# A change to a kernel

A Trainium2 kernel in raw Bass. Each change is traced through the code before it is run; then its result is given, and at the end why.

## The kernel

This version passes the check below. Parts that the changes do not touch are left out, as marked.

~~~python
from contextlib import ExitStack
import concourse.bass as bass
from concourse import mybir
F32 = mybir.dt.float32
F32R = mybir.dt.float32r
U32 = mybir.dt.uint32
ALU = mybir.AluOpType
ACT = mybir.ActivationFunctionType
AX = mybir.AxisListType
P = 128
HEAD = 4
EPS = 1e-5
GROUPS, PER_GROUP = 4, 4
TOP_GROUPS, TOP_K = 2, 4
ROUTED_SCALE = 2.5
SHARED = 2
BLOCK = 512
TILES = BLOCK // P
NEAR_ZERO = 2.0 ** -24
def macaron_kernel(nc, x, Wqkv_w, Wqkv_b, gn_w, gn_b, out_w, out_b, router_w, bias,
                   gate_w, up_w, down_w, sh_gate_w, sh_up_w, sh_down_w, out):
    BATCH, SEQ, D = x.shape
    E = router_w.shape[0]
    UNITS = SHARED + E
    PAIR = 2 * UNITS
    BT = SEQ // P
    NBLK = BATCH * SEQ // BLOCK
# ... lines 28 to 39 stand in the diff
    ATT_OPS = 20
    assert D == P and BT * P == SEQ and NBLK == 2 * BATCH and E == GROUPS * PER_GROUP
    x_v = x.rearrange("b (p j) d -> b p j d", j=BT)
    out_v = out.rearrange("b (p h j) d -> b h p j d", h=2, j=TILES)
    ctx = ExitStack()
    with ctx:
        def sb(name, shape, dt=F32):
            return ctx.enter_context(nc.sbuf_tensor(name, shape, dt))
        def pb(name):
            return ctx.enter_context(nc.psum_tensor(name, [P, 512], F32))
        def sem(name):
            return ctx.enter_context(nc.semaphore(name))
        X = sb("X", [P, BATCH * BT, P])
# ... lines 53 to 58 stand in the diff
        SU = sb("SU", [P, SUS, BLOCK])
        A = sb("A", [P, SLOTS, BLOCK])
        A_hi = sb("A_hi", [P, SLOTS, BLOCK], F32R)
        A_lo = sb("A_lo", [P, SLOTS, BLOCK], F32R)
        CB = sb("CB", [P, E, BLOCK])
# ... lines 64 to 88 left out
        masked = sb("masked", [P, TILES, E])
        top8 = sb("top8", [P, TILES, 8])
        idx8 = sb("idx8", [P, TILES, 8], U32)
        hot = sb("hot", [P, TILES, E, TOP_K])
        emask = sb("emask", [P, TILES, E])
# ... lines 94 to 111 stand in the diff
        Wv_in = sb("Wv_in", [P, P])
        Wo_in = sb("Wo_in", [P, P])
        WkT = sb("WkT", [P, P])
        WvT = sb("WvT", [P, P])
        WoT = sb("WoT", [P, P])
        bk = sb("bk", [P, 1])
        bvb = sb("bvb", [P, P])
        bob = sb("bob", [P, P])
        gw = sb("gw", [P, 1])
        gb = sb("gb", [P, 1])
# ... lines 122 to 127 left out
        XA = sb("XA", [P, BT, P + 1])
        XAT = sb("XAT", [P, BT, P])
# ... lines 130 to 132 left out
        P1 = sb("P1", [P, P])
# ... lines 134 to 136 left out
        Mf = sb("Mf", [P, P])
# ... lines 138 to 148 left out
        gsc1 = sb("gsc1", [P, 1])
        gms = sb("gms", [P, 1])
        gsh = sb("gsh", [P, 1])
# ... lines 152 to 159 stand in the diff
        prepP = pb("prepP")
        backP = pb("backP")
        attP = pb("attP")
        combT = nc.dram_tensor("combT", [STEPS, E, BLOCK], F32, kind="Internal").ap()
        x_first, x_rest = sem("x_first"), sem("x_rest")
        w_in = [sem(f"w_in{i}") for i in range(1 + E // ESEM)]
        router_in, small_in = sem("router_in"), sem("small_in")
        const_seq = sem("const_seq")
        w_hi_done, w_lo_done = sem("w_hi_done"), sem("w_lo_done")
        setup_psum, setup_sb = sem("setup_psum"), sem("setup_sb")
        gate_done, up_done, down_done = sem("gate_done"), sem("up_done"), sem("down_done")
        silu_done, mul_done = sem("silu_done"), sem("mul_done")
        weighted, pool_weighted = sem("weighted"), sem("pool_weighted")
        high_done, low_done = sem("high_done"), sem("low_done")
# ... lines 174 to 184 stand in the diff
        att_pe = sem("att_pe")
        att_act = sem("att_act")
        xa_ready = sem("xa_ready")
        attended = sem("attended")
# ... lines 189 to 196 left out
        def _(sp):
# ... lines 198 to 206 left out
            for g in range(E // ESEM):
                for i, w in enumerate((gate_w, up_w, down_w)):
                    sp.dma_start(W_in[:, SHARED + g * ESEM:SHARED + (g + 1) * ESEM, i, :],
                                 w[g * ESEM:(g + 1) * ESEM].rearrange("e k m -> k e m")
                                 ).then_inc(w_in[1 + g], 16)
                if g == 0:
# ... lines 213 to 229 stand in the diff
                dst = out_v[bass.ds(blk // 2, 1), bass.ds(blk % 2, 1)]
                sp.dma_start(dst.rearrange("b h p j d -> (b h p) j d"),
                             X[:, bass.ds(blk * TILES, TILES), :]).then_inc(stored, 16)
            spread_weights(0, True)
            with sp.Fori(1, NBLK + 1) as t:
# ... lines 235 to 241 left out
        def _(pool):
            def split_low(unit):
                pool.wait_ge(w_hi_done, unit + 1)
                pool.tensor_tensor(W_lo[:, unit, :, :], W_in[:, unit, :, :],
                                   W_hi[:, unit, :, :].bitcast(F32),
                                   ALU.subtract).then_inc(w_lo_done, 1)
            def split_activations(n, slot):
                pool.wait_ge(high_done, n + 1)
                pool.tensor_tensor(A_lo[:, slot, :], A[:, slot, :], A_hi[:, slot, :].bitcast(F32),
                                   ALU.subtract).then_inc(low_done, 1)
            def step_rstd(t):
                pool.wait_ge(stats_seq, 4 * (t + 1))
                pool.tensor_tensor(rstd[:, :], vareps[:, :], half[:, 0:TILES],
# ... lines 255 to 260 stand in the diff
            pool.wait_ge(const_seq, 3)
            pool.affine_select(out=ident[:, :], in_=ident[:, :], compare_op=ALU.not_equal, fill=1.0,
                               base=0, pattern=[[-1, P]], channel_multiplier=1).then_inc(const_seq, 1)
            step_rstd(0)
            pool.memset(before[:, :, :, :], 1.0).then_inc(const_seq, 1)
            pool.memset(XA[:, :, :], 1.0).then_inc(const_seq, 1)
# ... lines 267 to 275 left out
            pool.affine_select(out=heads, in_=heads, compare_op=ALU.is_ge, fill=0.0, base=0,
                               pattern=[[-HEAD, P // HEAD], [0, HEAD]],
                               channel_multiplier=1).then_inc(const_seq, 1)
            pool.wait_ge(const_seq, 11)
            pool.affine_select(out=heads, in_=heads, compare_op=ALU.is_ge, fill=0.0, base=HEAD - 1,
                               pattern=[[HEAD, P // HEAD], [0, HEAD]],
                               channel_multiplier=-1).then_inc(const_seq, 1)
            def pair(p, first, attention, last):
# ... lines 284 to 318 stand in the diff
        @block.tensor
        def _(pe):
            def product(dst, hi_w, lo_w, hi_x, lo_x, start, stop):
                pe.matmul(dst, hi_w, hi_x, start=start, stop=False)
                pe.matmul(dst, lo_w, hi_x, start=False, stop=False)
                return pe.matmul(dst, hi_w, lo_x, start=False, stop=stop)
            def down(n, u, t):
# ... lines 326 to 329 left out
                product(yP[:, :], W_hi[:, w, 2, :], W_lo[:, w, 2, :], A_hi[:, u % SLOTS, :],
                        A_lo[:, u % SLOTS, :], w == 0, w == UNITS - 1).then_inc(down_done, 1)
            def transpose_back(t):
                pe.wait_ge(y_copied, t + 1)
                for j in range(TILES):
# ... lines 335 to 414 stand in the diff
                    if u < PAIR:
                        if first and u < UNITS:
                            pe.wait_ge(w_lo_done, u + 1)
                        if w == 0:
                            pe.wait_ge(xt_lo_ready, t0 + s + 1)
                        for i, (dst, done, left) in enumerate(((gateP[u % 2], gate_done, silu_done),
                                                               (upP[u % 2], up_done, mul_done))):
                            if not (first and u < 2):
                                pe.wait_ge(left, n + u - 1)
                            product(dst[:, :], W_hi[:, w, i, :], W_lo[:, w, i, :], XT_hi[:, s, :],
# ... lines 425 to 439 stand in the diff
                        attention_stage(u, p - ATT0)
            pe.wait_ge(const_seq, IDENT_AT)
# ... lines 442 to 458 stand in the diff
        def _(act):
            def split_high(unit):
                if unit == 0:
                    act.wait_ge(w_in[0], 48)
                if unit >= SHARED and (unit - SHARED) % ESEM == 0:
                    act.wait_ge(w_in[1 + (unit - SHARED) // ESEM], 48)
                act.copy(W_hi[:, unit, :, :], W_in[:, unit, :, :]).then_inc(w_hi_done, 1)
# ... lines 466 to 481 stand in the diff
            def copy_weights(t):
# ... lines 483 to 511 stand in the diff
                n, t0 = PAIR * p, 2 * p
                for u in range(PAIR + (LAG + 1 if last else 0)):
                    w, s = u % UNITS, u // UNITS
                    if w == LAG and not (first and s == 0):
                        copy_y(t0 + s - 1)
                    if u < PAIR:
                        act.wait_ge(gate_done, n + u + 1)
# ... lines 519 to 526 stand in the diff
                            act.wait_ge(mul_done, n + v + 1)
                        else:
                            act.wait_ge(*weighted_by(t0 + v // UNITS, v % UNITS))
# ... lines 530 to 541 stand in the diff
                        if w == 17:
# ... lines 543 to 576 stand in the diff
        def _(dve):
            def merge_stats(seq, base, halves, nmean_out, var_out, tmp):
                dve.wait_ge(seq, base + 1)
                dve.tensor_tensor(tmp[:, 0, :], halves[:, :, 1], halves[:, :, 4], ALU.add)
# ... lines 581 to 588 left out
                dve.tensor_tensor(var_out, tmp[:, 3, :], tmp[:, 4, :], ALU.add).then_inc(seq, 1)
            def stats(t, blk):
                for j in range(TILES):
                    ins = dve.bn_stats(bst[:, j, :], X[:, bass.ds(blk * TILES + j, 1), :]
# ... lines 593 to 603 stand in the diff
                if part == 0:
                    dve.wait_ge(logits_done, t + 1)
                    flat = prepP[:, 0:TILES * E]
# ... lines 607 to 677 left out
                if part == 7:
# ... lines 679 to 684 left out
                    dve.tensor_reduce(wsum[:, :], wsel[:, :, :], AX.X, ALU.add).then_inc(norm_seq, 1)
                    dve.wait_ge(norm_seq, 3 * t + 1)
                    dve.tensor_scalar(wsum[:, :], wsum[:, :], 1e-20, None, ALU.add).then_inc(norm_seq, 1)
                    dve.wait_ge(norm_seq, 3 * t + 2)
# ... lines 689 to 695 stand in the diff
                xb = X[:, bass.ds(blk * TILES, TILES), :].rearrange("p j d -> p (j d)")
                dve.scalar_tensor_tensor(xb, backP[:, :], 0.5, xb, ALU.mult,
# ... lines 698 to 721 stand in the diff
                                             ALU.mult, ALU.add)
                    dve.scalar_tensor_tensor(rv[:, :], bvb[:, :], float(SEQ), attP[:, P:2 * P],
# ... lines 724 to 730 stand in the diff
                    dve.wait_ge(att_seq, v + 9)
                    dve.tensor_tensor(Mm[:, :], Mf[:, :], blk1[:, :], ALU.mult).then_inc(att_seq, 1)
                if u == 25:
                    dve.wait_ge(att_pe, 12 * b + 7)
                    dve.wait_ge(att_act, 6 * b + 5)
# ... lines 736 to 742 stand in the diff
                    dve.tensor_copy(gmean[:, :], attP[:, 2 * P:2 * P + 1])
                    dve.tensor_tensor(dev[:, :], chmean[:, :], attP[:, 2 * P:2 * P + 1],
                                      ALU.subtract).then_inc(att_seq, 1)
# ... lines 746 to 756 stand in the diff
                    dve.tensor_tensor(gms[:, :], gmean[:, :], gsc1[:, :], ALU.mult)
                    dve.tensor_scalar(ATs[:, :], AT[:, 0:P], gsc1[:, :], None, ALU.mult).then_inc(att_seq, 1)
                    dve.wait_ge(att_seq, v + 17)
                    dve.tensor_tensor(gsh[:, :], gb[:, :], gms[:, :], ALU.subtract).then_inc(att_seq, 1)
                    dve.wait_ge(att_seq, v + 18)
                    dve.scalar_tensor_tensor(z1[:, :], AT[:, P:P + 1], gsc1[:, :], gsh[:, :],
# ... lines 763 to 792 stand in the diff
                                  ALU.mult).then_inc(weighted, 1)
            def pair(p, first, attention, last):
                n, t0 = PAIR * p, 2 * p
                for u in range(PAIR):
                    w, s = u % UNITS, u // UNITS
                    if w in (13, 14) and not (last and s == 1):
                        dve.wait_ge(route_seq, ROUTE_OPS * (t0 + s + 1) + (21 if w == 13 else 22))
                    if not (first and u == 0):
                        weight(p, u - 1, first)
                    dve.wait_ge(silu_done, n + u + 1)
                    dve.wait_ge(up_done, n + u + 1)
                    if w < SHARED:
                        if not (first and u < SLOTS):
                            dve.wait_ge(low_done, n + u + 1 - SLOTS)
                        dst = A[:, u % SLOTS, :]
                    else:
                        if (w - SUS) in POOL_WEIGHTED:
# ... lines 810 to 816 stand in the diff
                        if w == 0:
                            if first and s == 0:
                                dve.wait_ge(x_rest, 16 * BATCH)
# ... lines 820 to 848 stand in the diff
            residual(STEPS - 1, NBLK - 1)
_INS = ["L0_attn_x", "L0_attn_Wqkv_w", "L0_attn_Wqkv_b", "L0_attn_gn_w", "L0_attn_gn_b",
        "L0_attn_out_w", "L0_attn_out_b", "L0_ffn_router_w", "L0_ffn_bias", "L0_ffn_gate_w",
# ... lines 852 to 871 left out
~~~

## The check

Each version is built for the chip and then run in the instruction-level simulator with its race detector on. The run must end, and the outputs must be finite and agree with the reference within bounds. A version can fail by a data race, a semaphore race, a deadlock, NaN or inf, wrong values, a read of memory that it has not written, or a refusal by the build. The simulator fills memory that was never written with NaN and refuses most reads of bytes that still belong to an earlier tile.

## Change 1, to the kernel above

~~~diff
--- before.py
+++ after.py
@@ -28,12 +28,14 @@
     STEPS = 2 * NBLK
     PAIRS = STEPS // 2
     LAST = PAIRS - 1
-    ATT0, ATT1 = 1, BATCH + 1
+    ATT0, ATT1 = 2, BATCH + 2
     LAG = 4
     SUS = 3
     SLOTS = 4
     POOL_WEIGHTED = (9, 11, 13, 15)
     ESEM = 4
+    CSEM = 2
+    AHEAD = 8
     ROUTE_OPS = 27
     IDENT_AT = 4
     CONSTS = 12
@@ -53,6 +55,7 @@
         W_in = sb("W_in", [P, UNITS, 3, P])
         W_hi = sb("W_hi", [P, UNITS, 3, P], F32R)
         W_lo = sb("W_lo", [P, UNITS, 3, P], F32R)
+        XT = sb("XT", [P, BLOCK])
         XT_hi = sb("XT_hi", [P, 2, BLOCK], F32R)
         XT_lo = sb("XT_lo", [P, 2, BLOCK], F32R)
         S = sb("S", [P, 2, BLOCK])
@@ -94,18 +97,18 @@
         wsel = sb("wsel", [P, TILES, E])
         wsum = sb("wsum", [P, TILES])
         wrec = sb("wrec", [P, TILES])
-        comb = sb("comb", [P, TILES, E])
-        CT = sb("CT", [E, BLOCK])
+        comb = sb("comb", [P, P])
+        CT = sb("CT", [E * TILES, P])
         ones = sb("ones", [P, P])
         ident = sb("ident", [P, P])
+        warm = sb("warm", [P, 1])
         half = sb("half", [P, BT])
         before = sb("before", [P, TILES, GROUPS, GROUPS])
         enum = sb("enum", [P, TILES, E, TOP_K])
         blk1 = sb("blk1", [P, P])
         blkm = sb("blkm", [P, P])
         R_in = sb("R_in", [E, P])
-        RT_hi = sb("RT_hi", [P, E], F32R)
-        RT_lo = sb("RT_lo", [P, E], F32R)
+        RT = sb("RT", [P, E])
         ebias = sb("ebias", [P, TILES, E])
         Wq = sb("Wq", [P, P + 1])
         Wk_in = sb("Wk_in", [P, P])
@@ -152,8 +155,8 @@
         z1 = sb("z1", [P, 1])
         zb = sb("zb", [P, P])
         ATs = sb("ATs", [P, P])
-        Bm = sb("Bm", [P, P])
-        brow = sb("brow", [P, P])
+        Bm = P1
+        brow = Mf
         gateP = [pb("gateP0"), pb("gateP1")]
         upP = [pb("upP0"), pb("upP1")]
         yP = pb("yP")
@@ -174,11 +177,12 @@
         y_copied, y_back, x_updated = sem("y_copied"), sem("y_back"), sem("x_updated")
         stats_seq, rstd_ready, xn_ready = sem("stats_seq"), sem("rstd_ready"), sem("xn_ready")
         xt_done, xt_hi_ready, xt_lo_ready = sem("xt_done"), sem("xt_hi_ready"), sem("xt_lo_ready")
+        xt_ready = sem("xt_ready")
         logits_done, silu_route, route_seq = sem("logits_done"), sem("silu_route"), sem("route_seq")
         norm_seq = sem("norm_seq")
         z_ready, row_added = sem("z_ready"), sem("row_added")
         ct_done, ct_ready, ct_stored = sem("ct_done"), sem("ct_ready"), sem("ct_stored")
-        cb_in = [sem(f"cb_in{i}") for i in range(E // ESEM)]
+        cb_in = [sem(f"cb_in{i}") for i in range(E // CSEM)]
         stored = sem("stored")
         att_seq = sem("att_seq")
         att_pow = sem("att_pow")
@@ -213,17 +217,28 @@
                     sp.dma_start(X[:, TILES:BT, :], x_v[0][:, TILES:BT, :]).then_inc(x_rest, 16)
             for b in range(1, BATCH):
                 sp.dma_start(X[:, b * BT:(b + 1) * BT, :], x_v[b]).then_inc(x_rest, 16)
+            for dst, src in ((Wq[:, 0:P], Wqkv_w[0:P]),
+                             (Wq[:, P:P + 1], Wqkv_b[0:P].unsqueeze(1)),
+                             (Wk_in[:, :], Wqkv_w[P:2 * P]),
+                             (Wv_in[:, :], Wqkv_w[2 * P:3 * P]),
+                             (Wo_in[:, :], out_w),
+                             (bk[:, :], Wqkv_b[P:2 * P].unsqueeze(1)),
+                             (gw[:, :], gn_w.unsqueeze(1)),
+                             (gb[:, :], gn_b.unsqueeze(1)),
+                             (bvb[:, :], Wqkv_b[2 * P:3 * P].unsqueeze(0).broadcast_to([P, P])),
+                             (bob[:, :], out_b.unsqueeze(0).broadcast_to([P, P]))):
+                sp.dma_start(dst, src).then_inc(small_in, 16)
             def spread_weights(t, first):
                 sp.wait_ge(ct_ready, t + 1)
-                sp.dma_start(combT[bass.ds(t, 1)].rearrange("o e n -> (o e) n"),
+                sp.dma_start(combT[bass.ds(t, 1)].rearrange("o e (j p) -> (o e j) p", p=P),
                              CT[:, :]).then_inc(ct_stored, 16)
                 sp.wait_ge(ct_stored, 16 * (t + 1))
-                for g in range(E // ESEM):
+                for g in range(E // CSEM):
                     if not first:
-                        sp.wait_ge(high_done, UNITS * (t - 1) + SHARED + (g + 1) * ESEM)
-                    src = combT[bass.ds(t, 1), g * ESEM:(g + 1) * ESEM, :]
-                    sp.dma_start(CB[:, g * ESEM:(g + 1) * ESEM, :],
-                                 src.broadcast_to([P, ESEM, BLOCK])).then_inc(cb_in[g], 16)
+                        sp.wait_ge(high_done, UNITS * (t - 1) + SHARED + (g + 1) * CSEM)
+                    src = combT[bass.ds(t, 1), g * CSEM:(g + 1) * CSEM, :]
+                    sp.dma_start(CB[:, g * CSEM:(g + 1) * CSEM, :],
+                                 src.broadcast_to([P, CSEM, BLOCK])).then_inc(cb_in[g], 16)
             def store(t):
                 sp.wait_ge(x_updated, t + 1)
                 blk = t - NBLK
@@ -255,6 +270,10 @@
                                    ALU.pow).then_inc(rstd_ready, 1)
                 pool.wait_ge(rstd_ready, 2 * t + 1)
                 pool.tensor_tensor(shift[:, :], nmean[:, :], rstd[:, :], ALU.mult).then_inc(rstd_ready, 1)
+            def next_low(t, q):
+                pool.wait_ge(xt_hi_ready, t + 1)
+                pool.tensor_tensor(XT_lo[:, q, :], XT[:, :], XT_hi[:, q, :].bitcast(F32),
+                                   ALU.subtract).then_inc(xt_lo_ready, 1)
             pool.memset(ident[:, :], 0.0).then_inc(const_seq, 1)
             pool.memset(half[:, :], -0.5).then_inc(const_seq, 1)
             pool.memset(ones[:, :], 1.0).then_inc(const_seq, 1)
@@ -284,35 +303,40 @@
                 n = PAIR * p
                 for u in range(PAIR):
                     w, s = u % UNITS, u // UNITS
-                    if first and u + LAG < UNITS:
-                        split_low(u + LAG)
+                    if first and u + AHEAD < UNITS:
+                        split_low(u + AHEAD)
                     if w in POOL_WEIGHTED:
                         pool.wait_ge(mul_done, n + u + 1)
                         pool.wait_ge(low_done, n + u + 1 - SLOTS)
-                        pool.wait_ge(cb_in[(w - SHARED) // ESEM], 16 * (2 * p + s + 1))
+                        pool.wait_ge(cb_in[(w - SHARED) // CSEM], 16 * (2 * p + s + 1))
                         pool.tensor_tensor(A[:, u % SLOTS, :], SU[:, u % SUS, :], CB[:, w - SHARED, :],
                                            ALU.mult).then_inc(pool_weighted, 1)
                     if w == 1 and not (last and s == 1):
                         step_rstd(2 * p + s + 1)
-                    if attention and u == 10:
+                    if w == 7 and not (last and s == 1):
+                        next_low(2 * p + s + 1, (s + 1) % 2)
+                    if attention and u == 5:
                         pool.wait_ge(att_seq, ATT_OPS * (p - ATT0) + 4)
                         pool.tensor_tensor(arstd[:, :], avar[:, :], half[:, :],
                                            ALU.pow).then_inc(att_pow, 1)
                         pool.wait_ge(att_pow, 3 * (p - ATT0) + 1)
                         pool.tensor_tensor(ashift[:, :], anmean[:, :], arstd[:, :],
                                            ALU.mult).then_inc(att_pow, 1)
-                    if attention and u == 28:
+                    if attention and u == 30:
                         pool.wait_ge(att_seq, ATT_OPS * (p - ATT0) + 15)
                         pool.tensor_tensor(grstd[:, :], gvar[:, :], half[:, 0:1],
                                            ALU.pow).then_inc(att_pow, 1)
                     if not (first and u == 0):
                         split_activations(n + u - 1, (u - 1) % SLOTS)
-            for unit in range(LAG):
+            next_low(0, 0)
+            for unit in range(AHEAD):
                 split_low(unit)
             pair(0, True, False, False)
+            for p in range(1, ATT0):
+                pair(p, False, False, False)
             with pool.Fori(ATT0, ATT1) as p:
                 pair(p, False, True, False)
-            with pool.Fori(ATT1, LAST) as p:
+            for p in range(ATT1, LAST):
                 pair(p, False, False, False)
             pair(LAST, False, False, True)
             split_activations(PAIR * PAIRS - 1, (PAIR - 1) % SLOTS)
@@ -335,80 +359,76 @@
                     mm = pe.transpose(backP[:, j * P:(j + 1) * P], YT[:, j * P:(j + 1) * P], ident[:, :])
                 mm.then_inc(y_back, 1)
             def transpose_next(t):
-                pe.wait_ge(xn_ready, t + 1)
+                pe.wait_ge(xn_ready, 2 * (t + 1))
                 for j in range(TILES):
                     mm = pe.transpose(prepP[:, j * P:(j + 1) * P], XN[:, j, :], ident[:, :])
                 mm.then_inc(xt_done, 1)
-            def logits(t, q):
-                pe.wait_ge(xt_lo_ready, t + 1)
+            def logits(t):
+                pe.wait_ge(xt_ready, t + 1)
                 for j in range(TILES):
-                    hi, lo = XT_hi[:, q, j * P:(j + 1) * P], XT_lo[:, q, j * P:(j + 1) * P]
-                    mm = product(prepP[:, j * E:(j + 1) * E], hi, lo, RT_hi[:, :], RT_lo[:, :], True, True)
+                    mm = pe.matmul(prepP[:, j * E:(j + 1) * E], XT[:, j * P:(j + 1) * P], RT[:, :],
+                                   start=True, stop=True)
                 mm.then_inc(logits_done, 1)
             def transpose_weights(t):
                 pe.wait_ge(route_seq, ROUTE_OPS * (t + 1))
-                for j in range(TILES):
-                    mm = pe.transpose(prepP[0:E, j * P:(j + 1) * P], comb[:, j, :], ident[:, :])
-                mm.then_inc(ct_done, 1)
+                pe.transpose(prepP[:, 0:P], comb[:, :], ident[:, :]).then_inc(ct_done, 1)
             def attention_stage(u, b):
                 v = ATT_OPS * b
-                if u in (12, 14):
-                    g = (u - 12) // 2
-                    if g == 0:
-                        pe.wait_ge(xa_ready, b + 1)
-                    else:
-                        pe.wait_ge(att_act, 6 * b + 1)
-                    for j in range(TILES):
-                        mm = pe.transpose(attP[:, j * P:(j + 1) * P], XA[:, g * TILES + j, 0:P], ident[:, :])
-                    mm.then_inc(att_pe, 1)
-                if u == 16:
-                    pe.wait_ge(att_act, 6 * b + 2)
+                if u == 12:
+                    pe.wait_ge(xa_ready, b + 1)
                     for j in range(BT):
                         mm = pe.matmul(attP[:, 0:P + 1], XA[:, j, 0:P], XA[:, j, :],
                                        start=(j == 0), stop=(j == BT - 1))
                     mm.then_inc(att_pe, 1)
-                if u == 18:
-                    pe.wait_ge(att_act, 6 * b + 3)
+                if u in (12, 15):
+                    g = (u - 12) // 3
+                    if g == 0:
+                        pe.wait_ge(x_updated, 2 * (b + ATT0))
+                    else:
+                        pe.wait_ge(att_act, 6 * b + 2)
+                    for j in range(TILES):
+                        mm = pe.transpose(backP[:, j * P:(j + 1) * P], XA[:, g * TILES + j, 0:P], ident[:, :])
+                    mm.then_inc(att_pe, 1)
+                if u == 17:
+                    pe.wait_ge(att_act, 6 * b + 1)
                     pe.wait_ge(att_seq, v + 5)
                     pe.matmul(attP[:, 0:P], GS[:, 0:P], WvT[:, :], start=True, stop=True)
                     pe.matmul(attP[:, P:2 * P], s_row[:, :], WvT[:, :], start=True, stop=True)
                     pe.matmul(attP[:, 2 * P:3 * P], s_row[:, :], ident[:, :],
                               start=True, stop=True).then_inc(att_pe, 1)
-                if u == 20:
+                if u == 19:
                     pe.wait_ge(att_seq, v + 8)
                     pe.matmul(attP[:, 0:P], WkT[:, :], P1[:, :], start=True, stop=True).then_inc(att_pe, 1)
-                if u == 22:
+                if u == 21:
                     pe.wait_ge(att_seq, v + 10)
                     pe.matmul(attP[:, 0:P + 1], Mm[:, :], Wq[:, :], start=True, stop=True)
                     pe.matmul(attP[:, 2 * P:3 * P], Wq[:, 0:P], Mm[:, :],
                               start=True, stop=True).then_inc(att_pe, 1)
-                if u == 24:
+                if u == 23:
                     pe.wait_ge(att_act, 6 * b + 5)
                     pe.matmul(attP[:, 0:P + 1], Am[:, :], Gc[:, :], start=True, stop=True).then_inc(att_pe, 1)
                 if u == 26:
                     pe.wait_ge(att_seq, v + 12)
                     pe.matmul(attP[:, 2 * P:2 * P + 1], blkm[:, :], chmean[:, :],
                               start=True, stop=True).then_inc(att_pe, 1)
-                if u == 27:
+                if u == 28:
                     pe.wait_ge(att_seq, v + 14)
                     pe.matmul(attP[:, 3 * P:3 * P + 1], blkm[:, :], dev2[:, :],
                               start=True, stop=True).then_inc(att_pe, 1)
-                if u == 29:
+                if u == 32:
                     pe.wait_ge(att_seq, v + 19)
                     pe.matmul(attP[:, 0:P], ATs[:, :], WoT[:, :], start=True, stop=True)
                     pe.matmul(attP[:, P:2 * P], zb[:, :], WoT[:, :], start=True, stop=True).then_inc(att_pe, 1)
-                if u in (31, 33):
-                    g = (u - 31) // 2
-                    if g == 0:
-                        pe.wait_ge(att_act, 6 * b + 6)
-                        pe.wait_ge(att_seq, v + 20)
-                    else:
-                        pe.wait_ge(attended, 2 * b + 1)
-                    for j in range(TILES):
-                        mm = pe.matmul(attP[:, j * P:(j + 1) * P], XAT[:, g * TILES + j, :], Bm[:, :],
-                                       start=True, stop=True)
-                    mm.then_inc(att_pe, 1)
-            def pair(p, first, attention, last):
+                if u == 34:
+                    pe.wait_ge(att_act, 6 * b + 6)
+                    pe.wait_ge(att_seq, v + 20)
+                    pe.wait_ge(x_updated, 2 * (b + ATT0) + 1)
+                    for g, bank in enumerate((attP, backP)):
+                        for j in range(TILES):
+                            mm = pe.matmul(bank[:, j * P:(j + 1) * P], XAT[:, g * TILES + j, :], Bm[:, :],
+                                           start=True, stop=True)
+                        mm.then_inc(att_pe, 1)
+            def pair(p, first, attention, last, after=False):
                 n, t0 = PAIR * p, 2 * p
                 for u in range(PAIR + (LAG if last else 0)):
                     w, s = u % UNITS, u // UNITS
@@ -425,15 +445,19 @@
                                     XT_lo[:, s, :], True, True).then_inc(done, 1)
                     if not (first and u < LAG):
                         down(n, u - LAG, t0 + (u - LAG) // UNITS)
-                    if w == 5 and not (first and s == 0):
+                    if w == 6 and not (first and s == 0):
+                        if attention and s == 1:
+                            pe.wait_ge(att_act, 6 * (p - ATT0) + 3)
+                        if s == 0 and after:
+                            pe.wait_ge(attended, 2 * (p - ATT0 + 1))
                         transpose_back(t0 + s - 1)
-                    if first and u == 2:
+                    if first and u == 1:
                         transpose_weights(0)
                     if not (last and s >= 1):
-                        if w == 4:
+                        if w == 5:
                             transpose_next(t0 + s + 1)
                         if w == 7:
-                            logits(t0 + s + 1, (s + 1) % 2)
+                            logits(t0 + s + 1)
                         if w == 16:
                             transpose_weights(t0 + s + 1)
                     if attention:
@@ -442,17 +466,19 @@
             pe.wait_ge(router_in, 32)
             pe.transpose(attP[:, 3 * P:3 * P + E], R_in[:, :], ident[0:E, 0:E]).then_inc(setup_psum, 1)
             transpose_next(0)
-            pe.wait_ge(setup_sb, 2)
-            logits(0, 0)
+            pe.wait_ge(setup_sb, 1)
+            logits(0)
             pe.wait_ge(small_in, 16 * 10)
             for i, w in enumerate((Wk_in, Wv_in, Wo_in)):
                 mm = pe.transpose(attP[:, i * P:(i + 1) * P], w[:, :], ident[:, :])
             mm.then_inc(setup_psum, 1)
             pair(0, True, False, False)
+            for p in range(1, ATT0):
+                pair(p, False, False, False)
             with pe.Fori(ATT0, ATT1) as p:
-                pair(p, False, True, False)
-            with pe.Fori(ATT1, LAST) as p:
-                pair(p, False, False, False)
+                pair(p, False, True, False, True)
+            for p in range(ATT1, LAST):
+                pair(p, False, False, False, p == ATT1)
             pair(LAST, False, False, True)
             transpose_back(STEPS - 1)
         @block.scalar
@@ -466,16 +492,16 @@
             def copy_y(t):
                 act.wait_ge(down_done, UNITS * (t + 1))
                 act.copy(YT[:, :], yP[:, :]).then_inc(y_copied, 1)
-            def normalise(t, blk):
+            def normalise(t, blk, half_of):
                 act.wait_ge(rstd_ready, 2 * (t + 1))
-                for j in range(TILES):
+                for j in range(2 * half_of, 2 * half_of + 2):
                     ins = act.activation(XN[:, j, :], X[:, bass.ds(blk * TILES + j, 1), :]
                                          .rearrange("p o d -> p (o d)"), ACT.Identity,
                                          scale=rstd[:, j:j + 1], bias=shift[:, j:j + 1])
                 ins.then_inc(xn_ready, 1)
             def next_high(t, q):
-                act.wait_ge(xt_done, t + 1)
-                act.copy(XT_hi[:, q, :], prepP[:, :]).then_inc(xt_hi_ready, 1)
+                act.wait_ge(xt_ready, t + 1)
+                act.copy(XT_hi[:, q, :], XT[:, :]).then_inc(xt_hi_ready, 1)
             def route_silu(t):
                 act.wait_ge(route_seq, ROUTE_OPS * t + 3)
                 act.activation(sil[:, :, :], lg[:, :, :], ACT.Silu).then_inc(silu_route, 1)
@@ -483,29 +509,29 @@
                 act.wait_ge(ct_done, t + 1)
                 if not (isinstance(t, int) and t == 0):
                     act.wait_ge(ct_stored, 16 * t)
-                act.copy(CT[:, :], prepP[0:E, :]).then_inc(ct_ready, 1)
+                act.copy(CT[:, :], prepP[0:E * TILES, 0:P]).then_inc(ct_ready, 1)
             def attention_stage(u, b):
-                if u in (11, 12):
-                    if u == 11:
+                if 7 <= u < 11:
+                    if u == 7:
                         act.wait_ge(att_pow, 3 * b + 2)
-                    for j in range(TILES * (u - 11), TILES * (u - 10)):
+                    for j in range(2 * (u - 7), 2 * (u - 6)):
                         ins = act.activation(XA[:, j, 0:P], X[:, bass.ds(b * BT + j, 1), :]
                                              .rearrange("p o d -> p (o d)"), ACT.Identity,
                                              scale=arstd[:, j:j + 1], bias=ashift[:, j:j + 1])
-                    if u == 12:
+                    if u == 10:
                         ins.then_inc(xa_ready, 1)
-                if u in (13, 15):
-                    g = (u - 13) // 2
-                    act.wait_ge(att_pe, 12 * b + 1 + g)
-                    act.copy(XAT[:, g * TILES:(g + 1) * TILES, :], attP[:, :]).then_inc(att_act, 1)
-                if u == 17:
-                    act.wait_ge(att_pe, 12 * b + 3)
+                if u == 13:
+                    act.wait_ge(att_pe, 12 * b + 1)
                     act.copy(GS[:, :], attP[:, 0:P + 1]).then_inc(att_act, 1)
-                if u == 23:
+                if u in (13, 16):
+                    g = (u - 13) // 3
+                    act.wait_ge(att_pe, 12 * b + 2 + g)
+                    act.copy(XAT[:, g * TILES:(g + 1) * TILES, :], backP[:, :]).then_inc(att_act, 1)
+                if u == 22:
                     act.wait_ge(att_pe, 12 * b + 6)
                     act.copy(AT[:, :], attP[:, 0:P + 1]).then_inc(att_act, 1)
                     act.copy(Am[:, :], attP[:, 2 * P:3 * P]).then_inc(att_act, 1)
-                if u == 30:
+                if u == 33:
                     act.wait_ge(att_pe, 12 * b + 10)
                     act.copy(Bm[:, :], attP[:, 0:P]).then_inc(att_act, 1)
             def pair(p, first, attention, last):
@@ -519,8 +545,10 @@
                         if not (first and u < 2):
                             act.wait_ge(mul_done, n + u - 1)
                         act.activation(S[:, u % 2, :], gateP[u % 2][:, :], ACT.Silu).then_inc(silu_done, 1)
-                    if first and u + LAG < UNITS:
-                        split_high(u + LAG)
+                    if first and u == 1:
+                        copy_weights(0)
+                    if first and u + AHEAD < UNITS:
+                        split_high(u + AHEAD)
                     if u <= PAIR and not (first and u == 0):
                         v = u - 1
                         if v % UNITS < SHARED:
@@ -530,12 +558,10 @@
                         if not (first and v < SLOTS):
                             act.wait_ge(down_done, n + v + 1 - SLOTS)
                         act.copy(A_hi[:, v % SLOTS, :], A[:, v % SLOTS, :]).then_inc(high_done, 1)
-                    if first and u == 2:
-                        copy_weights(0)
                     if not (last and s >= 1):
-                        if w == 2:
-                            normalise(t0 + s + 1, 2 * ((p + s) % BATCH) + (1 - s))
-                        if w == 5:
+                        if w in (2, 3):
+                            normalise(t0 + s + 1, 2 * ((p + s) % BATCH) + (1 - s), w - 2)
+                        if w == 6:
                             next_high(t0 + s + 1, (s + 1) % 2)
                         if w == 9:
                             route_silu(t0 + s + 1)
@@ -543,34 +569,28 @@
                             copy_weights(t0 + s + 1)
                     if attention:
                         attention_stage(u, p - ATT0)
-            for dst, src in ((Wq[:, 0:P], Wqkv_w[0:P]),
-                             (Wq[:, P:P + 1], Wqkv_b[0:P].unsqueeze(1)),
-                             (Wk_in[:, :], Wqkv_w[P:2 * P]),
-                             (Wv_in[:, :], Wqkv_w[2 * P:3 * P]),
-                             (Wo_in[:, :], out_w),
-                             (bk[:, :], Wqkv_b[P:2 * P].unsqueeze(1)),
-                             (gw[:, :], gn_w.unsqueeze(1)),
-                             (gb[:, :], gn_b.unsqueeze(1)),
-                             (bvb[:, :], Wqkv_b[2 * P:3 * P].unsqueeze(0).broadcast_to([P, P])),
-                             (bob[:, :], out_b.unsqueeze(0).broadcast_to([P, P]))):
-                act.dma_start(dst, src).then_inc(small_in, 16)
-            normalise(0, 0)
+            act.wait_ge(const_seq, 2)
+            act.activation(warm[:, :], half[:, 0:1], ACT.Silu)
+            normalise(0, 0, 0)
+            normalise(0, 0, 1)
             next_high(0, 0)
             act.wait_ge(setup_psum, 1)
-            act.copy(RT_hi[:, :], attP[:, 3 * P:3 * P + E]).then_inc(setup_sb, 1)
+            act.copy(RT[:, :], attP[:, 3 * P:3 * P + E]).then_inc(setup_sb, 1)
             for unit in range(SHARED):
+                split_high(unit)
+            route_silu(0)
+            for unit in range(SHARED, AHEAD):
                 split_high(unit)
             act.wait_ge(setup_psum, 2)
             act.copy(WkT[:, :], attP[:, 0:P]).then_inc(setup_sb, 1)
             act.copy(WvT[:, :], attP[:, P:2 * P]).then_inc(setup_sb, 1)
             act.copy(WoT[:, :], attP[:, 2 * P:3 * P]).then_inc(setup_sb, 1)
-            route_silu(0)
-            for unit in range(SHARED, LAG):
-                split_high(unit)
             pair(0, True, False, False)
+            for p in range(1, ATT0):
+                pair(p, False, False, False)
             with act.Fori(ATT0, ATT1) as p:
                 pair(p, False, True, False)
-            with act.Fori(ATT1, LAST) as p:
+            for p in range(ATT1, LAST):
                 pair(p, False, False, False)
             pair(LAST, False, False, True)
         @block.vector
@@ -593,11 +613,13 @@
                                        .rearrange("p o d -> p (o d)"))
                 ins.then_inc(stats_seq, 1)
                 merge_stats(stats_seq, 4 * t, bst, nmean[:, :], vareps[:, :], parts)
-            def next_low(t, q):
-                dve.wait_ge(xt_hi_ready, t + 1)
-                dve.tensor_tensor(XT_lo[:, q, :], prepP[:, :], XT_hi[:, q, :].bitcast(F32),
-                                  ALU.subtract).then_inc(xt_lo_ready, 1)
+            def next_full(t):
+                dve.wait_ge(xt_done, t + 1)
+                if not (isinstance(t, int) and t == 0):
+                    dve.wait_ge(xt_lo_ready, t)
+                dve.tensor_copy(XT[:, :], prepP[:, :]).then_inc(xt_ready, 1)
             G16 = TILES * GROUPS
+            comb_v = comb[:, 0:E * TILES].rearrange("p (e j) -> p j e", j=TILES)
             def route(t, part):
                 base = ROUTE_OPS * t
                 sel4 = sel[:, :, :].rearrange("p t (g i) -> p (t g) i", i=PER_GROUP)
@@ -689,7 +711,7 @@
                     dve.reciprocal(wrec[:, :], wsum[:, :]).then_inc(norm_seq, 1)
                     dve.wait_ge(norm_seq, 3 * t + 3)
                     rec = wrec[:, :].unsqueeze(2).broadcast_to([P, TILES, E])
-                    dve.scalar_tensor_tensor(comb[:, :, :], wsel[:, :, :], ROUTED_SCALE, rec,
+                    dve.scalar_tensor_tensor(comb_v, wsel[:, :, :], ROUTED_SCALE, rec,
                                              ALU.mult, ALU.mult).then_inc(route_seq, 1)
             def residual(t, blk):
                 dve.wait_ge(y_back, t + 1)
@@ -698,24 +720,24 @@
                                          ALU.add).then_inc(x_updated, 1)
             def attention_stage(u, b):
                 v = ATT_OPS * b
-                if 6 < u <= 9 or u == 10:
-                    j0 = 2 * (u - 7)
-                    if u == 7:
+                if 1 <= u <= 4:
+                    j0 = 2 * (u - 1)
+                    if u == 1:
                         dve.wait_ge(x_updated, 2 * b + 2)
                     for j in (j0, j0 + 1):
                         ins = dve.bn_stats(ast[:, j, :], X[:, bass.ds(b * BT + j, 1), :]
                                            .rearrange("p o d -> p (o d)"))
-                    if u == 10:
+                    if u == 4:
                         ins.then_inc(att_seq, 1)
                         merge_stats(att_seq, v, ast, anmean[:, :], avar[:, :], aparts)
-                if u == 17:
-                    dve.wait_ge(att_act, 6 * b + 3)
+                if u == 16:
+                    dve.wait_ge(att_act, 6 * b + 1)
                     dve.tensor_scalar(s_row[:, :], ones[:, :], GS[:, P:P + 1], None,
                                       ALU.mult).then_inc(att_seq, 1)
                     dve.tensor_scalar(Gc[:, P:P + 1], GS[:, P:P + 1], 1.0 / SEQ, None, ALU.mult)
                     dve.tensor_scalar(nmu[:, :], GS[:, P:P + 1], -1.0 / SEQ / SEQ, None, ALU.mult)
                     dve.tensor_scalar(Gn[:, :], GS[:, 0:P], 1.0 / SEQ, None, ALU.mult).then_inc(att_seq, 1)
-                if u == 19:
+                if u == 18:
                     dve.wait_ge(att_pe, 12 * b + 4)
                     dve.wait_ge(att_seq, v + 6)
                     dve.scalar_tensor_tensor(P1[:, :], bvb[:, :], GS[:, P:P + 1], attP[:, 0:P],
@@ -724,7 +746,7 @@
                                              ALU.mult, ALU.add).then_inc(att_seq, 1)
                     dve.scalar_tensor_tensor(Gc[:, 0:P], attP[:, 2 * P:3 * P], nmu[:, :], Gn[:, :],
                                              ALU.mult, ALU.add).then_inc(att_seq, 1)
-                if u == 21:
+                if u == 20:
                     dve.wait_ge(att_pe, 12 * b + 5)
                     dve.scalar_tensor_tensor(Mf[:, :], rv[:, :], bk[:, :], attP[:, 0:P],
                                              ALU.mult, ALU.add).then_inc(att_seq, 1)
@@ -736,7 +758,7 @@
                     dve.tensor_tensor(quad[:, :], attP[:, 0:P], AT[:, 0:P], ALU.mult).then_inc(att_seq, 1)
                     dve.tensor_tensor(chmean[:, :], attP[:, P:P + 1], AT[:, P:P + 1],
                                       ALU.add).then_inc(att_seq, 1)
-                if u == 26:
+                if u == 27:
                     dve.wait_ge(att_seq, v + 12)
                     dve.tensor_reduce(chvar[:, :], quad[:, :], AX.X, ALU.add)
                     dve.wait_ge(att_pe, 12 * b + 8)
@@ -746,11 +768,11 @@
                     dve.wait_ge(att_seq, v + 13)
                     dve.scalar_tensor_tensor(dev2[:, :], dev[:, :], dev[:, :], chvar[:, :],
                                              ALU.mult, ALU.add).then_inc(att_seq, 1)
-                if u == 27:
+                if u == 29:
                     dve.wait_ge(att_pe, 12 * b + 9)
                     dve.tensor_scalar(gvar[:, :], attP[:, 3 * P:3 * P + 1], EPS, None,
                                       ALU.add).then_inc(att_seq, 1)
-                if u == 28:
+                if u == 31:
                     dve.wait_ge(att_pow, 3 * b + 3)
                     dve.tensor_tensor(gsc1[:, :], grstd[:, :], gw[:, :], ALU.mult).then_inc(att_seq, 1)
                     dve.wait_ge(att_seq, v + 16)
@@ -763,30 +785,30 @@
                                              ALU.mult, ALU.add).then_inc(z_ready, 1)
                     dve.wait_ge(z_ready, b + 1)
                     dve.tensor_scalar(zb[:, :], ones[:, :], z1[:, :], None, ALU.mult).then_inc(att_seq, 1)
-                if u == 30:
+                if u == 33:
                     dve.wait_ge(att_pe, 12 * b + 10)
                     dve.wait_ge(att_act, 6 * b + 6)
                     dve.tensor_tensor(brow[:, :], attP[:, P:2 * P], bob[:, :], ALU.add).then_inc(att_seq, 1)
-                if u in (31, 33):
-                    g = (u - 31) // 2
-                    xb = X[:, bass.ds(b * BT + g * TILES, TILES), :]
+                if u == 34:
                     dve.wait_ge(att_seq, v + 20)
-                    dve.tensor_tensor(xb, xb, brow[:, :].unsqueeze(1).broadcast_to([P, TILES, P]),
-                                      ALU.add).then_inc(row_added, 1)
-                if u in (32, 34):
-                    g = (u - 32) // 2
-                    xb = X[:, bass.ds(b * BT + g * TILES, TILES), :].rearrange("p j d -> p (j d)")
-                    dve.wait_ge(att_pe, 12 * b + 11 + g)
-                    dve.wait_ge(row_added, 2 * b + 1 + g)
-                    dve.tensor_tensor(xb, attP[:, :], xb, ALU.add).then_inc(attended, 1)
+                    for g in range(BT // TILES):
+                        xb = X[:, bass.ds(b * BT + g * TILES, TILES), :]
+                        dve.tensor_tensor(xb, xb, brow[:, :].unsqueeze(1).broadcast_to([P, TILES, P]),
+                                          ALU.add).then_inc(row_added, 1)
+                if u == 35:
+                    for g, bank in enumerate((attP, backP)):
+                        xb = X[:, bass.ds(b * BT + g * TILES, TILES), :].rearrange("p j d -> p (j d)")
+                        dve.wait_ge(att_pe, 12 * b + 11 + g)
+                        dve.wait_ge(row_added, 2 * b + 1 + g)
+                        dve.tensor_tensor(xb, bank[:, :], xb, ALU.add).then_inc(attended, 1)
             def weight(p, u, first):
                 n, w, s = PAIR * p, u % UNITS, u // UNITS
                 if w < SHARED or w in POOL_WEIGHTED:
                     return
                 e = w - SHARED
                 dve.wait_ge(mul_done, n + u + 1)
-                if e % ESEM == 0 or w - 1 in POOL_WEIGHTED:
-                    dve.wait_ge(cb_in[e // ESEM], 16 * (2 * p + s + 1))
+                if e % CSEM == 0 or w - 1 in POOL_WEIGHTED:
+                    dve.wait_ge(cb_in[e // CSEM], 16 * (2 * p + s + 1))
                 if not (first and u < SLOTS):
                     dve.wait_ge(low_done, n + u + 1 - SLOTS)
                 dve.tensor_tensor(A[:, u % SLOTS, :], SU[:, u % SUS, :], CB[:, e, :],
@@ -810,7 +832,7 @@
                             dve.wait_ge(*weighted_by(t0 + s, w - SUS))
                         dst = SU[:, u % SUS, :]
                     dve.tensor_tensor(dst, upP[u % 2][:, :], S[:, u % 2, :], ALU.mult).then_inc(mul_done, 1)
-                    if w == 6 and not (first and s == 0):
+                    if w == 7 and not (first and s == 0):
                         residual(t0 + s - 1, 2 * ((p - 1 + s) % BATCH) + (1 - s))
                     if not (last and s == 1):
                         t, blk = t0 + s + 1, 2 * ((p + s) % BATCH) + (1 - s)
@@ -820,29 +842,29 @@
                             if not first:
                                 dve.wait_ge(mul_done, n)
                             stats(t, blk)
-                        if w == 5:
-                            next_low(t, (s + 1) % 2)
+                        if w == 6:
+                            next_full(t)
                         if 8 <= w < 16:
                             route(t, w - 8)
                     if attention:
                         attention_stage(u, p - ATT0)
+            dve.memset(comb[:, :], 0.0)
             dve.wait_ge(x_first, 16)
             stats(0, 0)
-            dve.wait_ge(setup_sb, 1)
-            dve.tensor_tensor(RT_lo[:, :], attP[:, 3 * P:3 * P + E], RT_hi[:, :].bitcast(F32),
-                              ALU.subtract).then_inc(setup_sb, 1)
-            next_low(0, 0)
+            next_full(0)
             dve.wait_ge(router_in, 32)
             dve.wait_ge(const_seq, CONSTS)
-            dve.tensor_scalar(blkm[:, :], blk1[:, :], 1.0 / HEAD, None, ALU.mult)
+            dve.tensor_scalar(blkm[:, :], blk1[:, :], 1.0 / HEAD, None, ALU.mult).then_inc(attended, 2)
             for part in range(8):
                 if part in (5, 6):
                     dve.wait_ge(route_seq, 21 if part == 5 else 22)
                 route(0, part)
             pair(0, True, False, False)
+            for p in range(1, ATT0):
+                pair(p, False, False, False)
             with dve.Fori(ATT0, ATT1) as p:
                 pair(p, False, True, False)
-            with dve.Fori(ATT1, LAST) as p:
+            for p in range(ATT1, LAST):
                 pair(p, False, False, False)
             pair(LAST, False, False, True)
             weight(LAST, PAIR - 1, False)
~~~

### Trace

1. Hunks in order.
- Constants: ATT0/ATT1 become 2 and BATCH+2; CSEM=2 and AHEAD=8 are new.
- Buffers: XT is new. comb becomes [P, P], CT [64, 128]. RT_hi/RT_lo become RT, and `warm` is new. `Bm = P1` and `brow = Mf` alias.
- Semaphores: xt_ready is new; cb_in grows from 4 to 8.
- SP: ten small loads move here from ACT; spread_weights uses CT's new layout and groups of two.
- Pool: next_low moves here from DVE; AHEAD prefetch; attention at u=5 and u=30.
- PE: logits in plain F32, one weight transpose, new attention stages that use backP, transpose_back at w=6 with extra waits.
- ACT: normalise in halves, next_high from XT, copy_weights(0) at u=1, new attention stages, a warm-up Silu.
- DVE: next_full, comb_v, attention shifts, residual at w=7, `.then_inc(attended, 2)`, memset of comb.
- Some Fori loops become Python loops.

2. Sizes: E=16, UNITS=18, PAIR=36. SBUF per partition: XT +2048, comb +256, CT −1536, Bm and brow −1024, RT −64, warm a few bytes. The sum is negative, so no space question.

3. Startup. Does it close a cycle?
- DVE: stats(0) raises stats_seq to 4, so Pool's step_rstd(0) raises rstd_ready to 2.
- ACT waits const_seq 2. Pool's ident and half memsets supply it, so `warm` reads written bytes. Both normalise halves then raise xn_ready to 2.
- PE's `xn_ready, 2 * (t + 1)` =2 is met; xt_done=1; DVE next_full(0) gives xt_ready=1 (the xt_lo wait is skipped at int 0).
- ACT next_high and then RT give setup_sb=1, and logits(0) needs exactly that. DVE no longer contributes to setup_sb, and the PE wait fell from 2 to 1.
- route_silu(0) waits route_seq 3 from DVE's route, which needs logits_done. setup_psum 2 needs small_in 160: ten SP loads × 16, with no visible wait ahead of them except in spread_weights, which is called later.
- Pool next_low(0,0), then split_low(0..7), fed by ACT's split_high(0..7). No cycle.

4. XT reuse. DVE rewrites XT at w=6 after `dve.wait_ge(xt_lo_ready, t)`. That follows Pool's read, which follows ACT's read by xt_hi_ready. PE's logits read of XT is behind logits_done, which DVE awaited in route part 0. XT_hi[q] and XT_lo[q] were last read by the previous step's gate/up; ACT at w=6 has passed gate_done of the current step, later on PE's in-order matmuls, and Pool follows through xt_hi_ready. PE waits xt_lo_ready t0+s+1 at w=0. Every reader is ordered.

5. prepP. The transpose at w=5 follows xn_ready, produced by ACT after the earlier copy_weights. logits at w=7 follows xt_ready, raised by the DVE copy out of prepP. The w=16 transpose waits route_seq 27(t+1). In the first pair PE transposes at u=1 and ACT copies at u=1, before normalise at u=2 and 3. Closed.

6. Layout of comb. comb_v puts (j, e) in column e*4+j. The transpose makes row e*4+j, column p. CT row e*4+j is stored at `(o e j) p`, which is combT[e, j*128+p], the token order of XN's transpose. The transpose reads all 128 columns; `dve.memset(comb[:, :], 0.0)` fills 64..127. `prepP[0:E * TILES, 0:P]` is [64,128], equal to CT. Values and shapes agree.

7. CB groups. DVE experts are 0–6, 8, 10, 12, 14, 15; Pool takes 7, 9, 11, 13 and waits every time. Even experts wait; 1, 3, 5, 15 follow their even neighbour on DVE. Refill for g waits high_done 18(t−1)+2+2(g+1), the A_hi copy of that group's last unit. All reads are covered.

8. Attention counters for batch b, in pair p=b+2.
- att_pe: Gram 1, backP transposes 2 and 3, u=17 4, u=19 5, u=21 6, u=23 7, u=26 8, u=28 9, u=32 10, u=34 11 and 12.
- att_act: GS 1, XAT 2 and 3, AT 4, Am 5, Bm 6.
- att_seq: u=4 gives 4; u=16 5, 6; u=18 7, 8; u=20 9, 10; u=25 11, 12; u=27 13, 14; u=29 15; u=31 16–19; u=33 20.
- att_pow: 2 at u=5, 3 at u=30.
Every quoted wait matches: GS at 1, s_row at att_act 1, PE u=17 at v+5, u=19 at v+8, u=32 at v+19. Each producer sits at an earlier or equal u, and at equal u the order holds: DVE u=33 waits ACT u=33's Bm, which waits PE u=32.

9. backP, newly shared. Residual of step 2p−1 at u=7 raises x_updated to 2p; PE u=12 waits `2 * (b + ATT0)` =2p. The second transposes wait att_act 6b+2. At u=24 transpose_back waits 6b+3, after the last XAT copy. Residual at u=25 makes 2p+1, awaited at u=34. DVE reads backP at u=35 and increments attended. Next pair's u=6 waits attended.
Does that count work? At p=2 the wait is 2, met by the initial increment on blkm. At p=3 it is 4 = 2+2. At p=ATT1 it is 2*(BATCH+1), the total, through `p == ATT1`. All from DVE, in order.

10. Is `.then_inc(attended, 2)` legal? The Trainium skill's overview says compute semaphores increment by 1, set against DMA's 16. It shows no refusal of 2 for an engine instruction, and no printed line settles it. A residual risk stays here.

11. attP between engines. u=12 Gram: xa_ready depends on DVE stats of this pair, later than DVE's u=35 attP read of the previous one. PE u=21 waits v+10 (Mf read done), u=23 att_act 5, u=26 v+12, u=28 v+14, u=34 att_act 6 and v+20. At u=35 DVE reads attP while PE may be writing backP, a different bank. No collision; the PSUM page requires separation by bank × quadrant.

12. Aliases. P1 is read by PE at u=19; Bm is written after att_pe 10 and read at u=34; the next P1 write at u=18 comes after DVE waited att_pe 12b+12. Mf is read by the Mm product before PE u=21; brow is written after att_pe 10 and read under row_added, awaited at u=35. Both close.

13. X timing. Attention on batch b ends in pair b+2. The second FFN's first stats for batch b is in pair BATCH+b−1 at u=18. That needs BATCH at least 4; at 3 it would be the same pair and too early. BATCH comes from x.shape and is not printed; `range(ATT1, LAST)` being useful and the explicit `p == ATT1` case both presume BATCH ≥ 4. At 4, DVE order plus weight's wait on mul_done n+u puts the u=35 writes before the u=18 reads. Conditional on the shape.

14. Operands. Pool's subtract reads and writes SBUF only, with the F32R output split_low already uses. The F32 matmul takes two SBUF F32 operands and writes 16 columns. Each logits column block is a single matmul, so a repeated start in the bank clears bits, not data.

15. No fault follows from the printed lines. The riskiest new access is PE's reuse of backP for attention output across the pair boundary, closed by `pe.wait_ge(attended, 2 * (p - ATT0 + 1))` with the initial 2. Left over are the increment of 2 and BATCH. A pass is forecast.

Verdict before the run: it passes the check (chance of passing: 85 in 100).

### Result

The version passed the check.

## Why change 1 passed

A near version failed with a data race:

~~~text
PsumBankConflict: PSUM bank conflict (core 0): Activation READ(prepP) and the earlier DVE READ(prepP) both use PSUM bank 5, partitions 0-31, and nothing orders them: the earlier instruction is DVE instruction #12 and engine Activation is only synchronized with DVE instructions through #11.
Prior Instruction I-5265 : DVE TensorCopy wait:S[xt_done]>=1 out=[dt.float32@XT_set:[[512, 128], [1, 512]]] in=[dt.float32@prepP_set:[[512, 128], [1, 512]]]  update:S[xt_ready]++1
Current Instruction I-3631 : ACT TensorCopy wait:S[xt_done]>=1 out=[dt.float32r@XT_hi_set:[[1024, 128], [1, 512]]] in=[dt.float32@prepP_set:[[512, 128], [1, 512]]]  update:S[xt_hi_ready]++1
~~~

From that version to this one (the hunks that bear on the fault; 6 others are left out):

~~~diff
--- before.py
+++ after.py
@@ -366,5 +365,4 @@
                 mm.then_inc(xt_done, 1)
             def logits(t):
-                pe.wait_ge(xt_hi_ready, t + 1)
                 pe.wait_ge(xt_ready, t + 1)
                 for j in range(TILES):
@@ -374,6 +372,5 @@
             def transpose_weights(t):
                 pe.wait_ge(route_seq, ROUTE_OPS * (t + 1))
-                pe.transpose(prepP[0:E * TILES, 0:P], comb[:, :, :].rearrange("p e j -> p (e j)"),
-                             ident[:, :]).then_inc(ct_done, 1)
+                pe.transpose(prepP[:, 0:P], comb[:, :], ident[:, :]).then_inc(ct_done, 1)
             def attention_stage(u, b):
                 v = ATT_OPS * b
@@ -623,4 +620,5 @@
                 dve.tensor_copy(XT[:, :], prepP[:, :]).then_inc(xt_ready, 1)
             G16 = TILES * GROUPS
+            comb_v = comb[:, 0:E * TILES].rearrange("p (e j) -> p j e", j=TILES)
             def route(t, part):
                 base = ROUTE_OPS * t
~~~

The place most easily broken is the read of `prepP` after `transpose_next`. Two engines need that block: DVE for the full-precision `XT`, ACT for `XT_hi`. In this version only DVE reads that block from the bank: `next_full` waits `xt_done` and does `dve.tensor_copy(XT[:, :], prepP[:, :])`. ACT waits `act.wait_ge(xt_ready, t + 1)` and copies from `XT[:, :]` in SBUF. That wait on `xt_ready`, with the changed source, keeps it right.

The near version's `next_high` waited `xt_done` and read `prepP[:, :]`, as the message's ACT line shows; its hunk is not among those printed. Its message names exactly that pair: DVE TensorCopy I-5265 and ACT TensorCopy I-3631, both started by `S[xt_done]>=1`, both reading `prepP` in bank 5, with nothing ordering them. Both are reads. The rule comes from the message and from the Trainium skill's PSUM page, which counts ScalarE-read with VectorE-read on one bank × quadrant as a collision.

The chain also lets a wait go from `logits`, `pe.wait_ge(xt_hi_ready, t + 1)`. `logits` overwrites the transposed block in `prepP`, whose sole reader is now DVE, so `xt_ready` alone is enough. `xt_hi_ready` now follows `xt_ready`, so Pool's `next_low` needs only the former.

The other differing lines printed, the transpose of the whole of `comb` and the view `comb_v`, have no part in that message.

The trace in hindsight. The forecast was right. Steps 1 and 5 hold what decided it, "next_high from XT" and "the DVE copy out of prepP"; neither said that two concurrent reads would have collided.

Step 8's counts hold when recounted; for example, ACT copies `Am` at u=22 and PE waits for it at u=23.

The pass settles step 10's doubt about `.then_inc(attended, 2)` for the build and simulator; for a chip, not run. Step 13's BATCH is unprinted; the check's shapes passed, other shapes not run. Step 3 rested partly on left-out router loads.

To carry over. When a change gives a PSUM bank a second reader on another engine, check that something orders the two reads, since read against read in one bank and quadrant is a conflict; reading the second copy from SBUF behind the first reader's semaphore removes it.
